# A change to a kernel

A Trainium2 kernel in raw Bass. Each change is traced through the code before it is run; then its result is given, and at the end why.

## The inputs

From the reference program:

~~~python
kernel_name = 'mk_lm_tower_d2_tok_ids256_r4_230e69'
~~~

The reference program's inputs, by name, type and shape:

~~~text
x: int32 [2, 1024]
L0_tok_W: float32 [50257, 64]
L0_attn_Wq: float32 [64, 64]
L0_attn_Wkv: float32 [128, 64]
L0_attn_Wproj: float32 [64, 64]
L0_attn_bproj: float32 [64]
L0_ffn_ln1_w: float32 [64]
L0_ffn_ln2_w: float32 [64]
L0_ffn_wq: float32 [64, 64]
L0_ffn_wk: float32 [32, 64]
L0_ffn_wv: float32 [32, 64]
L0_ffn_wo: float32 [64, 64]
L0_ffn_router_w: float32 [8, 64]
L0_ffn_w1: float32 [8, 170, 64]
L0_ffn_w2: float32 [8, 64, 170]
L0_ffn_w3: float32 [8, 170, 64]
L1_attn_u_w: float32 [192, 64]
L1_attn_u_b: float32 [192]
L1_attn_v_w: float32 [192, 64]
L1_attn_v_b: float32 [192]
L1_attn_o_w: float32 [64, 192]
L1_attn_o_b: float32 [64]
L1_attn_t_w: float32 [64, 64]
L1_attn_t_b: float32 [64]
L1_attn_pos_w: float32 [8, 1]
L1_attn_pos_b: float32 [8]
L1_attn_rpe_lw: float32 [3, 8, 8]
L1_attn_rpe_lb: float32 [3, 8]
L1_attn_out_w: float32 [192, 8]
L1_attn_out_b: float32 [192]
L1_ffn_weight: float32 [64, 64]
L1_ffn_bias: float32 [64]
~~~

## The kernel

This version passes the check below. Parts that the changes do not touch are left out, as marked.

~~~python
from contextlib import ExitStack
import numpy as np
import concourse.bass as bass
from concourse import mybir
F32 = mybir.dt.float32
F32R = mybir.dt.float32r
BF16 = mybir.dt.bfloat16
I32 = mybir.dt.int32
ALU = mybir.AluOpType
ACT = mybir.ActivationFunctionType
AXX = mybir.AxisListType.X
P = 128
B, N, C = 2, 1024, 64
NT = N // P
H1 = 8
NH, NKV, HD = 4, 2, 16
NE, HID = 8, 170
NPAIR = NE // 2
REM = HID - P
D1 = 192
R = 8
LAYERS = 3
L = N // 2
NB = N // L
NW = 3
WINDOW = {(0, 0): 0, (0, 1): 1, (1, 0): 2, (1, 1): 0}
NU = L // 2 // P
NM = L // P
NK = L // P
EARLY_AF = 7
GR = R + 1
NEG = -1.0e30
TERMS_Q = [0, 0, 0, 1, 1, 2]
TERMS_K = [0, 1, 2, 0, 1, 0]
MROW = 16 * len(TERMS_Q)
KROWS = MROW + 3
TOPK_OFF = float(NE)
ROW_CHUNKS = [(hh, i, c) for hh in range(NH) for i in range(NT) for c in range(i // 4 + 1)]
EARLY = 12
WIDE = len(ROW_CHUNKS) + EARLY
def row_bank(n):
    return n % 6 if n < WIDE else n % 2
def row_free(n):
    return n - 5 if n < WIDE + 2 else n - 1
def col_heads(j):
    return [(hh,) for hh in range(NH)] if j < 4 else [(0, 1), (2, 3)]
COL_STEPS = [(j, heads) for j in range(NT) for heads in col_heads(j)]
def col_steps(b, j):
    return b * len(COL_STEPS) + sum(len(col_heads(i)) for i in range(j + 1))
WCOLS = {}
_at = 0
for _n, _w in (("q1", P), ("kv1", 2 * P), ("proj1", P), ("q2", P), ("q2r", P), ("k2", 64), ("k2r", 64), ("v2", 64),
               ("wo2", P), ("v3", 2 * D1), ("u3", 2 * D1), ("o3", 3 * P), ("t3", P), ("w4", P),
               ("bproj", P), ("ub", 2 * D1), ("vb", 2 * D1), ("ob", P), ("tb", P), ("b4", P), ("ln2", P),
               ("ln1", 1), ("mask_c", P), ("mask_k", 16), ("eidx", P)):
    WCOLS[_n] = (_at, _at + _w)
    _at += _w
WTOT = _at
RCOLS = {}
_at = 0
for _n, _w in (("lag", 2 * P), ("ones", P), ("l0", P), ("l1", P), ("l2", P), ("pw", 1), ("pb", 1), ("b0", 1), ("b1", 1),
               ("b2", 1), ("outw", NW * D1), ("alt", NM * 2)):
    RCOLS[_n] = (_at, _at + _w)
    _at += _w
RTOT = _at
ECOLS = {}
# ... lines 67 to 70 left out
ETOT = _at
NSPLIT = ECOLS["rt"][1]
def spread(v, dim, n):
    v = v.unsqueeze(dim)
    shape = list(v.shape)
    shape[dim] = n
    return v.broadcast_to(shape)
def build(nc, idx, emb, pe, wpack, rpack, epack, ident, bfc, rope, tm, tu, tk, scr_q, scr_k, out):
    with ExitStack() as ctx:
        def sb(name, shape, dt=F32):
            return ctx.enter_context(nc.sbuf_tensor(name, shape, dt))
        def sem(name):
            return ctx.enter_context(nc.semaphore(name))
        ps = ctx.enter_context(nc.psum_tensor("ps", [P, 8, 512], F32))
# ... lines 85 to 88 left out
        idt = sb("idt", [P, P])
        bfc_s = sb("bfc_s", [P, 3 * P + B * NPAIR * P], BF16)
        arena = sb("arena", [P, 2 * NT * N])
# ... lines 92 to 97 left out
        xT = sb("xT", [P, N])
        st = sb("st", [P, 12, NT * B])
        rw = sb("rw", [P, 8, NT * B * NE])
        def W(name, lo=0, hi=None):
            a, b = WCOLS[name]
            return w[:, a + lo:(b if hi is None else a + hi)]
        def RP(name):
            a, b = RCOLS[name]
            return rp[:, a:b]
        def E(name, lo=0, hi=None):
            a, b = ECOLS[name]
            return ew[:, a - NSPLIT + lo:(b if hi is None else a + hi) - NSPLIT]
        def EP(piece, name, lo, hi):
            a = ECOLS[name][0]
            return piece[:, a + lo:a + hi]
        mask_ts, mask_st, ident_b = bfc_s[:, 0:P], bfc_s[:, P:2 * P], bfc_s[:, 2 * P:3 * P]
        def selw(b, pr):
            a = 3 * P + (b * NPAIR + pr) * P
            return bfc_s[:, a:a + P]
        def plan(region, *parts):
            at, views = 0, []
            for shape, dt in parts:
                cols = int(np.prod(shape)) // (2 if dt == BF16 else 1)
                v = region[:, at:at + cols]
                at += cols
                v = v if dt == F32 else v.bitcast(dt)
                names = ["a", "b", "c", "d"][:len(shape)]
                if len(shape) > 1:
                    v = v.rearrange("p (%s) -> p %s" % (" ".join(names), " ".join(names)),
                                    **dict(zip(names[1:], shape[1:])))
                views.append(v)
            assert at <= region.shape[1], (at, region.shape)
            return views
        qst, kst, yT, pt = plan(arena, ([B * NH, N], BF16), ([B * NKV, N], BF16), ([B, N], F32), ([2, NH, N], F32))
        _, _, _, pieces_q, pieces_k, e_raw = plan(arena, ([B * NH, N], BF16), ([B * NKV, N], BF16), ([B, N], F32),
                                                  ([3, N], BF16), ([3, N], BF16), ([NSPLIT], F32))
        _, _, rope_s, tm_s = plan(arena, ([B * NH, N], BF16), ([B * NKV, N], BF16), ([2, N], F32), ([2, NM, L], F32))
        fhl, sil, gh, wb, zp_ = plan(arena, ([NT, B, P], F32), ([2, 512], F32), ([2, 3, 512], F32),
                                     ([2, 512], F32), ([2, 512], F32))
        fhl = fhl.rearrange("p j b (q c) -> p j b q c", q=2)
        zacc = (xc[:].rearrange("p j b c -> p (j b c)"), sq[:].rearrange("p j b c -> p (j b c)"))
        us, vs, osp, prd = plan(arena, ([NT, 384], F32), ([NT, 384], F32), ([NB * NK, 2, 384], F32), ([4, 2, 384], F32))
        _, yT3 = plan(arena, ([NT, 384], F32), ([NT, 3, P], F32))
        gt2 = sb("gt2", [P, P])
        af = sb("af", [P, NK, 2, NW, D1])
        afx = sb("afx", [P, 2, NW, D1])
        cbd = sb("cbd", [P, 144])
        tmp = sb("tmp", [P, N])
        va2 = sb("va2", [P, NT, B, NKV, 32])
        mrow = sb("mrow", [32, 3, P], BF16)
        mtmp = sb("mtmp", [32, P])
        unused = sb("unused", [1, 16])
        wst = sb("wst", [P, N], BF16)
        with ExitStack() as experts:
            e_hi, e_lo, xs = (experts.enter_context(nc.sbuf_tensor(n, sh, F32R)) for n, sh in (
                ("e_hi", [P, NSPLIT]), ("e_lo", [P, NSPLIT]), ("xs", [P, B, N])))
        share = sb("share", [P, 2 * NSPLIT + B * N])
        pe_s, va1, kf1, qf1, qr, kr_, gt, rh, geo = plan(
            share, ([NT, C], F32), ([NT, 132], F32), ([NT, B, C], F32), ([N], F32), ([N], F32), ([N], F32),
            ([2, L], F32), ([4, 2 * P], F32), ([2, NM, 32], F32))
        kr = kr_[0:64]
# ... lines 159 to 164 left out
        def S(name):
            if name not in names:
                names[name] = sem(name)
            return names[name]
        def mm(o, l, r, start=True, stop=True, **kw):
            return nc.tensor.matmul(o, l, r, start=start, stop=stop, **kw)
        block = ctx.enter_context(nc.Block())
        @block.sync
        def _(sp):
            sp.dma_start(idx_s[:], idx).then_inc(ld_idx, 16)
            sp.dma_start(rp[:], rpack).then_inc(ld_rp, 16)
            sp.dma_start(idt[:], ident).then_inc(ld_id, 16)
            sp.dma_start(pe_s[:], pe).then_inc(ld_pe, 16)
            sp.dma_start(w[:], wpack).then_inc(ld_w, 16)
# ... lines 179 to 209 left out
        def _(pool):
            def step(ins):
                chain[0] += 1
                ins.then_inc(pool_chain, 1)
                pool.wait_ge(pool_chain, chain[0])
            chain = [0]
            pool.wait_ge(ld_idx, 16)
            for j in range(NT):
                for b in range(B):
                    n = j * B + b
                    nc.gpsimd.indirect_dma_start(
                        xc[:, j, b, :], None, emb,
                        bass.IndirectOffsetOnAxis(ap=idx_s[:, n:n + 1], axis=0)).then_inc(gathered, 16)
            nc.gpsimd.memset(geo[:], 0.0).then_inc(S("geo_zero"), 1)
            pool.wait_ge(S("geo_zero"), 1)
            nc.gpsimd.memset(geo[:, 0, :, 0:NW * GR].rearrange("p q (d n) -> p q d n", n=GR)[:, :, :, R], 2.0).then_inc(S("geo_ones"), 1)
            nc.gpsimd.memset(va1[:, :, P:P + 1], 1.0).then_inc(S("va1_ones"), 1)
            nc.gpsimd.memset(va2[:], 0.0).then_inc(S("va2_zero"), 1)
            pool.wait_ge(S("va2_zero"), 1)
            nc.gpsimd.memset(va2[:, :, :, :, HD:HD + 1], 1.0).then_inc(S("va2_ones"), 1)
            nc.gpsimd.memset(wst[:], 0.0).then_inc(S("wst_zero"), 1)
            pool.wait_ge(S("wst_zero"), 1)
            nc.gpsimd.memset(kst[MROW:KROWS], 1.0).then_inc(S("k_ones"), 1)
            for t in range(4):
                b, hf = t // 2, t % 2
                for pr in range(NPAIR):
                    n = t * NPAIR + pr
                    pool.wait_ge(S("zpair"), n + 1)
                    z = zacc[b][:, hf * 512:(hf + 1) * 512]
                    if pr == 0:
                        nc.gpsimd.tensor_copy(z, zp_[:, n % 2, :]).then_inc(S("zsum"), 1)
                    else:
                        pool.wait_ge(S("zsum"), n)
                        nc.gpsimd.tensor_tensor(z, z, zp_[:, n % 2, :], ALU.add).then_inc(S("zsum"), 1)
            pool.wait_ge(S("uv_silu"), NT)
            nc.gpsimd.tensor_tensor(veo[:, 1, 1], vs[:, 4:6], vs[:, 6:8], ALU.subtract).then_inc(S("odd"), 1)
            for n in range(NB * NK):
                kt, i = n // NB, n % NB
                for o in range(NB):
                    q = NB * n + o
                    pool.wait_ge(S("prd"), q + 1)
                    if i == 0:
                        dst = osp[:, o * NK + kt]
                    else:
                        dst = ssum[:, (kt % 2) * NB + o]
                        if kt >= 2:
                            pool.wait_ge(S("spectra"), NB * (kt - 2) + o + 1)
                    p1, p2 = prd[:, 2 * (q % 2)], prd[:, 2 * (q % 2) + 1]
                    nc.gpsimd.tensor_tensor(dst[:, 0], p1[:, 0], p1[:, 1], ALU.subtract).then_inc(S("part"), 1)
                    nc.gpsimd.tensor_tensor(dst[:, 1], p2[:, 0], p2[:, 1], ALU.add).then_inc(S("part"), 1)
        @block.tensor
        def _(pe):
            def transposes(src, banks, ready, value, done):
                pe.wait_ge(ready, value)
                for j in range(NT):
                    ins = nc.tensor.transpose(ps[:, banks + j // 4, (j % 4) * P:(j % 4 + 1) * P],
                                              src[:, j].rearrange("p b c -> p (b c)"), idt[:])
                    if j % 4 == 3:
                        ins.then_inc(done, 1)
# ... lines 269 to 279 left out
            for c in range(2):
                mm(ps[:, 4 + c], W("q1"), xT[:, c * 512:(c + 1) * 512]).then_inc(S("q1"), 1)
            pe.wait_ge(S("r_act"), LAYERS + 1)
            nc.tensor.transpose(ps[:, 7, 0:P], rh[:, 3, 0:P], idt[:])
            nc.tensor.transpose(ps[:, 7, P:2 * P], rh[:, 3, P:2 * P], idt[:]).then_inc(S("r_T"), 1)
            KVB = (0, 1, 2, 3)
            for j in range(NT):
                mm(ps[:, KVB[j // 2], (j % 2) * 256:(j % 2 + 1) * 256], xT[:, j * P:(j + 1) * P], W("kv1")).then_inc(S("kv1"), 1)
            pe.wait_ge(S("kf1"), 1)
            pe.wait_ge(S("va1"), 1)
# ... lines 290 to 316 left out
            def transfer(n, bank):
                lhs = gt2[:] if n == 2 * NK else gt[:, 1 - n % 2, n // 2 * P:(n // 2 + 1) * P]
                for x in range(2):
                    ins = mm(ps[:, bank + x, 0:288], lhs, RP("outw")[:, x * 288:(x + 1) * 288])
                ins.then_inc(S("afp"), 1)
# ... lines 322 to 386 left out
            def y_transposes(b, bank):
                pe.wait_ge(S("yT%d" % b), 2)
                for j in range(NT):
                    ins = nc.tensor.transpose(ps[:, bank + j // 4, (j % 4) * P:(j % 4 + 1) * P], yT[:, b, j * P:(j + 1) * P], idt[:])
                ins.then_inc(S("yTT"), 1)
# ... lines 392 to 395 left out
            pe.wait_ge(S("max_all"), 1)
            nc.tensor.transpose(ps[0:32, 6, 0:P], rw[:, 0, 0:32], idt[:]).then_inc(S("maxT"), 1)
            for n in range(EARLY // 2, EARLY):
                score_rows(1, n)
# ... lines 400 to 402 left out
            for b in range(B):
                for n, (j, heads) in enumerate(COL_STEPS):
# ... lines 405 to 407 left out
                    if b == 0 and n == len(COL_STEPS) - 2:
                        pe.wait_ge(S("max_all"), 2)
                        nc.tensor.transpose(ps[0:32, 0, 0:P], rw[:, 1, 0:32], idt[:]).then_inc(S("maxT"), 1)
                    if j >= 1 and heads[-1] == 1:
                        weighted(b, j - 1, 0)
# ... lines 413 to 425 left out
            ins.then_inc(S("o2"), 1)
            pe.wait_ge(S("fhl"), 2)
            for b in range(B):
                for j in range(NT):
# ... lines 430 to 442 left out
            z_at = [0]
            def up(t, pr, n3):
                b, hf = t // 2, t % 2
                n = u_at[0]
                u_at[0] += 1
                if n >= 3:
                    pe.wait_ge(S("gated"), n - 2)
                rhs = xs[:, b, hf * 512:(hf + 1) * 512]
                tile = 3 * pr + n3
                for m, name in enumerate(("w1", "w3")):
                    o = ps[:, 2 * (n % 3) + m]
                    mm(o, EP(e_hi, name, tile * P, (tile + 1) * P), rhs, start=True, stop=False)
                    ins = mm(o, EP(e_lo, name, tile * P, (tile + 1) * P), rhs, start=False, stop=True)
                ins.then_inc(S("up"), 1)
            def down(t, pr):
                n = t * NPAIR + pr
                b, hf = t // 2, t % 2
                if n == 0:
                    pe.wait_ge(S("wst"), 3)
                if n >= 1:
                    pe.wait_ge(S("zpair"), n)
                mm(ps[:, 7], selw(b, pr), wst[:, hf * 512:(hf + 1) * 512]).then_inc(S("wbp"), 1)
                pe.wait_ge(S("gated"), 3 * (n + 1))
                o = ps[:, 6]
                for k in range(2):
                    e = 2 * pr + k
                    mm(o[64 * k:64 * k + 64], E("w2m", e * 64, (e + 1) * 64), gh[:, n % 2, k, :], start=True, stop=False,
                       tile_position=(0, 64 * k), skip_group_check=True)
                mm(o, E("w2r", pr * P, (pr + 1) * P), gh[:, n % 2, 2, :], start=False, stop=True,
                   skip_group_check=True).then_inc(S("down"), 1)
            order = [(t, pr) for t in range(4) for pr in range(NPAIR)]
            pe.wait_ge(S("wT_src"), 1)
            for j in range(NT):
                ins = nc.tensor.transpose(ps[0:16, 6 + j // 4, (j % 4) * P:(j % 4 + 1) * P], rw[:, 7, j * 16:(j + 1) * 16], idt[:])
            ins.then_inc(S("wT"), 1)
            for n, (t, pr) in enumerate(order):
                for n3 in range(3):
                    up(t, pr, n3)
                if n >= 1:
                    down(*order[n - 1])
            down(*order[-1])
            pe.wait_ge(S("zsum"), 4 * NPAIR)
            pe.wait_ge(S("gated"), 48)
            for j in range(NT):
                for b in range(B):
                    ins = mm(ps[:, j // 4, (j % 4) * P + b * 64:(j % 4) * P + b * 64 + 64], zacc[b][:, j * P:(j + 1) * P], E("ii"))
            ins.then_inc(S("moe"), 1)
            transposes(x1, 2, S("n3"), 1, S("T3"))
            pe.wait_ge(S("xT3"), 4)
            def uv(n):
                tile = n % NT
                at = (tile // 4) * L + (1 - tile // 2 % 2) * (L // 2) + tile % 2 * P
                bank = 4 + n % 4 if n < NT else tile
                mm(ps[:, bank, 0:384], xT[:, at:at + P], W(("v3", "u3")[n // NT])).then_inc(S("uv"), 1)
            for n in range(2 * NT):
                if 4 <= n < NT:
# ... lines 499 to 523 left out
            def back_transposes(unit):
                for k in range(2):
                    n = 2 * unit + k
                    pe.wait_ge(S("y3"), n + 1)
                    if n >= 2:
                        pe.wait_ge(S("yT3"), n - 1)
                    for c in range(3):
                        ins = nc.tensor.transpose(ps[:, n % 2, c * P:(c + 1) * P],
                                                  y3[:, n % 2, c * P:(c + 1) * P], idt[:])
                    ins.then_inc(S("yTp"), 1)
            def output_projection(blk):
                pe.wait_ge(S("yT3"), 2 * NU * (blk + 1))
                for jj in range(4):
                    n = 2 * (2 * blk + jj - 2) if jj >= 2 else 2 * (2 * blk + 1 - jj) + 1
                    for c in range(3):
                        ins = mm(ps[:, 2 + blk, jj * P:(jj + 1) * P], yT3[:, n, c, :], W("o3", c * P, (c + 1) * P),
                                 start=(c == 0), stop=(c == 2))
                ins.then_inc(S("o3"), 1)
# ... lines 542 to 568 left out
        def _(act):
            chain = [0]
            def step(ins):
                chain[0] += 1
                ins.then_inc(act_chain, 1)
                act.wait_ge(act_chain, chain[0])
            def evac(bank, done_wait, value, out_sem, scale=None):
                act.wait_ge(done_wait, value)
                if scale is None:
                    nc.scalar.copy(xT[:, 0:512], ps[:, bank]).then_inc(out_sem, 1)
                else:
                    nc.scalar.activation(xT[:, 0:512], ps[:, bank], ACT.Copy, scale=scale).then_inc(out_sem, 1)
            loads = [0]
            def next_function(func):
                nc.scalar.activation(unused[:, loads[0]:loads[0] + 1], idt[0:1, 0:1], func).then_inc(S("tables"), 1)
                loads[0] += 1
            act.wait_ge(ld_id, 16)
# ... lines 586 to 601 left out
            act.wait_ge(S("qmin"), 1)
            nc.scalar.activation(qf1[:], tmp[:], ACT.Exp).then_inc(S("qexp"), 1)
            act.wait_ge(S("kmin"), 1)
            nc.scalar.activation(kf1[:], kf1[:], ACT.Exp).then_inc(S("kexp"), 1)
# ... lines 606 to 610 left out
            for s in range(2):
                act.wait_ge(S("gf"), s + 1)
                nc.scalar.copy(gt[:, s], ps[:, 4 + s]).then_inc(S("gt_done"), 1)
            nc.scalar.copy(gt2[:, 1:P], ps[:, 4, 1:P]).then_inc(S("gt_done"), 1)
            act.wait_ge(S("gf"), 3)
            nc.scalar.copy(gt2[:, 0:1], ps[:, 6, 0:1]).then_inc(S("gt_done"), 1)
            def af_copy(n, bank):
                act.wait_ge(S("afp"), n + 1)
                dst = afx[:, 1] if n == 2 * NK else af[:, n // 2, n % 2]
                nc.scalar.copy(dst.rearrange("p d c -> p (d c)").rearrange("p (x c) -> p x c", x=2),
                               ps[:, bank:bank + 2, 0:288]).then_inc(S("af_done"), 1)
# ... lines 622 to 632 left out
            act.wait_ge(S("qrot"), 2)
            nc.scalar.copy(pieces_q[:, 0], qr[:]).then_inc(S("rounded"), 1)
            act.wait_ge(S("qrot"), 3)
            nc.scalar.copy(pieces_k[0:64, 0], kr[:]).then_inc(S("rounded"), 1)
            act.wait_ge(S("rest"), 1)
            nc.scalar.copy(pieces_q[:, 1], tmp[:]).then_inc(S("rounded"), 1)
            act.wait_ge(S("rest"), 2)
            nc.scalar.copy(pieces_k[0:64, 1], qf1[0:64]).then_inc(S("rounded"), 1)
            act.wait_ge(S("v2"), 1)
            act.wait_ge(S("va2_ones"), 1)
# ... lines 643 to 646 left out
            act.wait_ge(S("af_done"), 1)
            nc.scalar.copy(afx[:, 0], af[:, 0, 0]).then_inc(S("af_done"), 1)
            for b in range(B):
                for step_n, (j, heads) in enumerate(COL_STEPS):
# ... lines 651 to 662 left out
                act.wait_ge(S("pv"), (b + 1) * NT)
                nc.scalar.copy(yT[:, b, 0:512], ps[:, 6]).then_inc(S("yT%d" % b), 1)
            next_function(ACT.Sqrt)
            evac(4, S("T2b"), 1, S("xT2b"))
            act.wait_ge(S("var2b"), 1)
            nc.scalar.activation(st[:, 3], st[:, 2], ACT.Sqrt).then_inc(S("rms2b"), 1)
            next_function(ACT.Exp)
            for b in range(B):
                act.wait_ge(S("Te"), 2 * b + 1)
                nc.scalar.copy(xs[:, b, 0:512], ps[:, 2 + 2 * b]).then_inc(S("xs%d" % b), 1)
            act.wait_ge(S("lmax"), 1)
            nc.scalar.activation(rw[:, 1], rw[:, 0], ACT.Exp).then_inc(S("lexp"), 1)
            next_function(ACT.Silu)
            for n in range(16):
                for n3 in range(3):
                    m = 3 * n + n3
                    act.wait_ge(S("up"), m + 1)
                    if m >= 2:
                        act.wait_ge(S("gated"), m - 1)
                    nc.scalar.activation(sil[:, m % 2], ps[:, 2 * (m % 3)], ACT.Silu).then_inc(S("silu"), 1)
                if n >= 1:
                    act.wait_ge(S("wbp"), n)
                    if n >= 3:
                        act.wait_ge(S("zpair"), n - 2)
                    nc.scalar.copy(wb[:, (n - 1) % 2], ps[:, 7]).then_inc(S("wb"), 1)
            act.wait_ge(S("wbp"), 16)
            act.wait_ge(S("zpair"), 14)
            nc.scalar.copy(wb[:, 1], ps[:, 7]).then_inc(S("wb"), 1)
            next_function(ACT.Sqrt)
            act.wait_ge(S("var3"), 1)
            nc.scalar.activation(st[:, 3], st[:, 2], ACT.Sqrt).then_inc(S("std3"), 1)
            next_function(ACT.Silu)
            act.wait_ge(S("T3"), 1)
            nc.scalar.copy(xT[:, 0:L // 2], ps[:, 2, 0:L // 2][:, ::-1]).then_inc(S("xT3"), 1)
            nc.scalar.copy(xT[:, L // 2:L], ps[:, 2, L // 2:L]).then_inc(S("xT3"), 1)
            def y_columns(n):
                act.wait_ge(S("yTp"), n + 1)
                src = ps[:, n % 2, 0:384].rearrange("p (c t) -> p c t", c=3)
                nc.scalar.copy(yT3[:, n], src[:, :, ::-1] if n % 2 else src).then_inc(S("yT3"), 1)
            for n in range(2 * NT):
                act.wait_ge(S("uv_read"), n + 1)
# ... lines 704 to 706 left out
            for unit in range(NB * NU):
                act.wait_ge(S("inv"), unit + 1)
                if unit >= 1:
                    act.wait_ge(S("inv_read"), unit)
                nc.scalar.copy(tmp[:, 0:384], ps[:, 4 + 2 * (unit % 2), 0:384]).then_inc(S("inv_even"), 1)
                for k in range(2):
                    if unit >= 1:
# ... lines 714 to 727 left out
        def _(dve):
            V = nc.vector
            chain = [0]
            def step(ins):
                chain[0] += 1
                ins.then_inc(dve_chain, 1)
                dve.wait_ge(dve_chain, chain[0])
            def evac(bank, done_wait, value, out_sem, scale=None):
                dve.wait_ge(done_wait, value)
                if scale is None:
                    V.tensor_copy(xT[:, 512:N], ps[:, bank]).then_inc(out_sem, 1)
                else:
                    V.tensor_scalar(xT[:, 512:N], ps[:, bank], scale, None, ALU.mult).then_inc(out_sem, 1)
            def per_token(v):
                return spread(v, 2, C)
            def flat3(t):
                return t[:].rearrange("p j b c -> p (j b) c")
            def flat2(t):
                return t[:].rearrange("p j b c -> p (j b c)")
            def centre(var_sem):
                step(V.tensor_reduce(st[:, 0], flat3(h), AXX, ALU.add))
                step(V.tensor_scalar(st[:, 0], st[:, 0], 1.0 / C, None, ALU.mult))
                step(V.tensor_tensor(flat3(xc), flat3(h), per_token(st[:, 0]), ALU.subtract))
                step(V.tensor_tensor(flat2(sq), flat2(xc), flat2(xc), ALU.mult))
                step(V.tensor_reduce(st[:, 1], flat3(sq), AXX, ALU.add))
                step(V.tensor_scalar(st[:, 1], st[:, 1], 1.0 / C, None, ALU.mult))
                V.tensor_scalar(st[:, 2], st[:, 1], 1e-5, None, ALU.add).then_inc(var_sem, 1)
            def weigh(n):
                dve.wait_ge(S("wb"), n + 1)
                dve.wait_ge(S("down"), n + 1)
                if n >= 2:
                    dve.wait_ge(S("zsum"), n - 1)
                V.tensor_tensor(zp_[:, n % 2], ps[:, 6], wb[:, n % 2], ALU.mult).then_inc(S("zpair"), 1)
            dve.wait_ge(ld_rp, 16)
            def square(i):
                dve.wait_ge(S("r_h"), i + 1)
                if i >= 1:
                    dve.wait_ge(S("r_ss"), i)
                V.tensor_tensor(rh[:, 1], rh[:, 0], rh[:, 0], ALU.mult).then_inc(S("r_sq"), 1)
            def normalise(i):
                dve.wait_ge(S("r_rms"), i + 1)
                step(V.tensor_scalar(rh[:, 2], rh[:, 2], 1e-8, None, ALU.add))
                step(V.reciprocal(rh[:, 2], rh[:, 2]))
                V.scalar_tensor_tensor(out=rh[:, 3], in0=rh[:, 0], scalar=0.0, in1=rh[:, 2], op0=ALU.max,
                                       op1=ALU.mult).then_inc(S("r_act"), 1)
# ... lines 773 to 791 left out
            qps = ps[:, 4:6].rearrange("p a t -> p (a t)")
            V.tensor_scalar(tmp[:], qps, 0.0, None, ALU.min).then_inc(S("qmin"), 1)
            dve.wait_ge(S("r_T"), 1)
            dve.wait_ge(S("geo_ones"), 1)
            step(V.tensor_copy(rh[:, 1], ps[:, 7, 0:2 * P]))
            for d in range(NW):
                plus, minus = (rh[:, 1, (2 * d + sd) * 32:(2 * d + sd + 1) * 32].rearrange("p (q r) -> p q r", r=R)
                               for sd in range(2))
                V.tensor_tensor(geo[:, 0, :, d * GR:d * GR + R], plus, minus, ALU.add).then_inc(S("geo_done"), 1)
                V.tensor_tensor(geo[:, 1, :, d * GR:d * GR + R], plus, minus, ALU.subtract).then_inc(S("geo_done"), 1)
            dve.wait_ge(S("kv1"), NT)
            kps = ps[:, 0:4].rearrange("p a (g k c) -> p (a g) k c", g=4, k=2)[:, :, 0, :]
# ... lines 804 to 811 left out
            V.tensor_tensor(cbd[:, 0:P], ps[:, 6, 0:P], W("mask_c"), ALU.mult).then_inc(S("cbd"), 1)
            V.tensor_scalar(cbd[:, P:144], W("mask_k"), ps[:, 6, P:P + 1], None, ALU.mult).then_inc(S("cbd"), 1)
# ... lines 814 to 840 left out
            dve.wait_ge(S("qk2"), 2)
            V.tensor_tensor(tmp[:], ps[:, 6:8].rearrange("p a t -> p (a t)"), rope_s[:, 1], ALU.mult).then_inc(S("qrot"), 1)
            dve.wait_ge(S("qrot"), 1)
            V.tensor_tensor(qr[:], qr[:], tmp[:], ALU.add).then_inc(S("qrot"), 1)
            dve.wait_ge(S("qrot"), 2)
            dve.wait_ge(S("qk2"), 4)
            step(V.tensor_tensor(kr[:], ps[0:64, 0:2].rearrange("p a t -> p (a t)"), rope_s[0:64, 0], ALU.mult))
            V.tensor_tensor(tmp[0:64], ps[0:64, 2:4].rearrange("p a t -> p (a t)"), rope_s[0:64, 1], ALU.mult).then_inc(S("krot"), 1)
            dve.wait_ge(S("krot"), 1)
            V.tensor_tensor(kr[:], kr[:], tmp[0:64], ALU.add).then_inc(S("qrot"), 1)
            dve.wait_ge(S("qrot"), 3)
            for n, (x, pcs, t) in enumerate(((qr[:], pieces_q, tmp[:]), (kr[:], pieces_k[0:64], qf1[0:64]))):
                dve.wait_ge(S("rounded"), n + 1)
                V.tensor_tensor(t, x, pcs[:, 0], ALU.subtract).then_inc(S("rest"), 1)
            for n, (pcs, t) in enumerate(((pieces_q, tmp[:]), (pieces_k[0:64], qf1[0:64]))):
                dve.wait_ge(S("rounded"), n + 3)
                V.tensor_tensor(pcs[:, 2], t, pcs[:, 1], ALU.subtract).then_inc(S("k_pieces"), 1)
            dve.wait_ge(S("k_pieces"), 2)
            dve.wait_ge(ld_e, 32)
            dve.wait_ge(S("af_done"), 2 * NK + 2)
            V.tensor_copy(e_hi[:], e_raw).then_inc(S("e_split"), 1)
            dve.wait_ge(S("e_split"), 1)
            V.tensor_tensor(e_lo[:], e_raw, e_hi[:].bitcast(F32), ALU.subtract).then_inc(S("e_split"), 1)
            def maxima(b):
                mx = rw[:, b, 0:32]
                m2 = rw[:, 2 + b, 0:32]
                for n, (hh, i, c) in enumerate(ROW_CHUNKS):
# ... lines 868 to 870 left out
                    dst = (mx if c == 0 else m2)[:, hh * NT + i:hh * NT + i + 1]
                    V.tensor_reduce(dst, ps[:, row_bank(n), 0:wd], AXX, ALU.max).then_inc(S("max_read"), 1)
                at = (b + 1) * len(ROW_CHUNKS)
                dve.wait_ge(S("max_read"), at)
# ... lines 875 to 884 left out
                step(V.tensor_copy(mrow[:, 1], mtmp[:]))
                V.tensor_tensor(mrow[:, 2], mtmp[:], mrow[:, 1], ALU.subtract).then_inc(S("max_pieces"), 1)
            maxima(0)
            maxima(1)
# ... lines 889 to 911 left out
            lo = fhl[:, :, :, 1, :].rearrange("p j b c -> p (j b) c")
            V.tensor_copy(hi.bitcast(F32R), flat3(xc)).then_inc(S("fhl"), 1)
            dve.wait_ge(S("fhl"), 1)
            V.tensor_tensor(lo, flat3(xc), hi, ALU.subtract).then_inc(S("fhl"), 1)
            step(V.tensor_tensor(flat2(h), flat2(h), flat2(x1), ALU.add))
            for b in range(B):
                dve.wait_ge(S("Te"), 2 * b + 2)
                V.tensor_copy(xs[:, b, 512:N], ps[:, 3 + 2 * b]).then_inc(S("xs%d" % b), 1)
            g3 = lambda k: rw[:, k].rearrange("p (g e) -> p g e", e=NE)
            each = lambda v: spread(v, 2, NE)
            dve.wait_ge(S("logits"), 1)
            lg = ps[:, 6, 0:P].rearrange("p (g e) -> p g e", e=NE)
            eidx = W("eidx").rearrange("p (g e) -> p g e", e=NE)
            step(V.tensor_reduce(st[:, 5], lg, AXX, ALU.max))
            V.tensor_tensor(g3(0), lg, each(st[:, 5]), ALU.subtract).then_inc(S("lmax"), 1)
            dve.wait_ge(S("lexp"), 1)
            step(V.tensor_reduce(st[:, 6], g3(1), AXX, ALU.add))
            step(V.reciprocal(st[:, 6], st[:, 6]))
            step(V.tensor_tensor(g3(2), g3(1), each(st[:, 6]), ALU.mult))
            step(V.tensor_copy(g3(3), g3(2)))
            for k in range(2):
                step(V.tensor_reduce(st[:, 7 + k], g3(3), AXX, ALU.max))
                step(V.tensor_tensor(g3(4), g3(3), each(st[:, 7 + k]), ALU.is_equal))
                step(V.scalar_tensor_tensor(out=g3(4), in0=g3(4), scalar=-TOPK_OFF, in1=eidx, op0=ALU.mult, op1=ALU.add))
                step(V.tensor_reduce(st[:, 9], g3(4), AXX, ALU.min))
                step(V.tensor_scalar(st[:, 9], st[:, 9], TOPK_OFF, None, ALU.add))
                step(V.tensor_tensor(g3(5 + k), eidx, each(st[:, 9]), ALU.is_equal))
                if k == 0:
                    step(V.scalar_tensor_tensor(out=g3(3), in0=g3(5), scalar=-2.0, in1=g3(3), op0=ALU.mult, op1=ALU.add))
            step(V.tensor_tensor(st[:, 7], st[:, 7], st[:, 8], ALU.add))
            step(V.tensor_scalar(st[:, 7], st[:, 7], 1e-9, None, ALU.add))
            step(V.reciprocal(st[:, 7], st[:, 7]))
            step(V.tensor_tensor(g3(5), g3(5), g3(6), ALU.add))
            step(V.tensor_tensor(g3(5), g3(5), g3(2), ALU.mult))
            V.tensor_tensor(g3(7), g3(5), each(st[:, 7]), ALU.mult).then_inc(S("wT_src"), 1)
            dve.wait_ge(S("wT"), 1)
            dve.wait_ge(S("wst_zero"), 1)
            wps = ps[0:16, 6:8].rearrange("p a t -> p (a t)")
            V.tensor_copy(wst[0:16], wps).then_inc(S("wst"), 1)
            dve.wait_ge(S("wst"), 1)
            step(V.tensor_tensor(tmp[0:16], wps, wst[0:16], ALU.subtract))
            V.tensor_copy(wst[32:48], tmp[0:16]).then_inc(S("wst"), 1)
            dve.wait_ge(S("wst"), 2)
            step(V.tensor_copy(tmp[32:48], wst[32:48]))
            step(V.tensor_copy(xT[0:16], tmp[32:48]))
            V.tensor_tensor(wst[64:80], tmp[0:16], xT[0:16], ALU.subtract).then_inc(S("wst"), 1)
            for n in range(16):
                for n3 in range(3):
                    m = 3 * n + n3
                    dve.wait_ge(S("silu"), m + 1)
                    if n >= 2 and n3 == 0:
                        dve.wait_ge(S("down"), n - 1)
                    V.tensor_tensor(gh[:, n % 2, n3], ps[:, 2 * (m % 3) + 1], sil[:, m % 2], ALU.mult).then_inc(S("gated"), 1)
                if n >= 1:
                    weigh(n - 1)
            weigh(15)
            dve.wait_ge(S("moe"), 1)
            step(V.tensor_tensor(flat2(h), flat2(h), ps[:, 0:2].rearrange("p a t -> p (a t)"), ALU.add))
            centre(S("var3"))
            dve.wait_ge(S("std3"), 1)
            step(V.reciprocal(st[:, 4], st[:, 3]))
            V.tensor_tensor(flat3(x1), flat3(xc), per_token(st[:, 4]), ALU.mult).then_inc(S("n3"), 1)
            dve.wait_ge(S("T3"), 2)
            V.tensor_copy(xT[:, L:L + L // 2], ps[:, 3, 0:L // 2][:, ::-1]).then_inc(S("xT3"), 1)
            V.tensor_copy(xT[:, L + L // 2:N], ps[:, 3, L // 2:L]).then_inc(S("xT3"), 1)
            dve.wait_ge(S("xT3"), 4)
            V.tensor_copy(st[:, 8], st[:, 4]).then_inc(S("T3_read"), 1)
            def uv_bias(n):
                dve.wait_ge(S("uv"), n + 1)
                bank = 4 + n % 4 if n < NT else n % NT
                dst = (vs if n < NT else us)[:, n % NT]
                V.tensor_tensor(dst, ps[:, bank, 0:384], W("vb" if n < NT else "ub"), ALU.add).then_inc(S("uv_read"), 1)
            for n in range(2 * NT):
                uv_bias(n)
            dve.wait_ge(S("uv_silu"), NT)
            V.tensor_tensor(veo[:, 0, 0], vs[:, 0:2], vs[:, 2:4], ALU.add).then_inc(S("even"), 1)
            V.tensor_tensor(veo[:, 1, 0], vs[:, 0:2], vs[:, 2:4], ALU.subtract).then_inc(S("even"), 1)
            V.tensor_tensor(veo[:, 0, 1], vs[:, 4:6], vs[:, 6:8], ALU.add).then_inc(S("even"), 1)
            def spectra(kt, o):
                q = NB * (NB * kt + 1) + o
                dve.wait_ge(S("part"), 2 * (q + 1))
                V.tensor_tensor(osp[:, o * NK + kt], osp[:, o * NK + kt], ssum[:, (kt % 2) * NB + o],
                                ALU.add).then_inc(S("spectra"), 1)
            dve.wait_ge(S("af_done"), 2 * NK + 2)
            for n in range(NB * NK):
                kt, i = n // NB, n % NB
                dve.wait_ge(S("spec"), n + 1)
                pcs = ps[:, 2 * (n % 4):2 * (n % 4) + 2, 0:384].rearrange("p s (b c) -> p s b c", b=B)
# ... lines 1000 to 1019 left out
            for unit in range(NB * NU):
# ... lines 1021 to 1024 left out
                step(V.tensor_tensor(y3[:, 0], tmp[:, 0:384], odd, ALU.add))
                V.tensor_tensor(y3[:, 1], tmp[:, 0:384], odd, ALU.subtract).then_inc(S("inv_read"), 1)
                dve.wait_ge(S("inv_read"), unit + 1)
                at = 4 * (unit // NU) + unit % NU
                V.tensor_tensor(y3[:, 0], y3[:, 0], us[:, at], ALU.mult).then_inc(S("y3"), 1)
                V.tensor_tensor(y3[:, 1], y3[:, 1], us[:, at + NU], ALU.mult).then_inc(S("y3"), 1)
            dve.wait_ge(S("o3"), 2)
            V.tensor_tensor(flat2(xc), flat2(xc), ps[:, 2:4].rearrange("p a t -> p (a t)"), ALU.subtract).then_inc(S("d3"), 1)
            evac(5, S("T3b"), 2, S("xT3b"))
            dve.wait_ge(S("t3"), 1)
# ... lines 1035 to 1038 left out
            step(V.tensor_tensor(flat2(sq), flat2(xc), flat2(xc), ALU.mult))
            V.tensor_reduce(st[:, 2], flat3(sq), AXX, ALU.add).then_inc(S("var3b"), 1)
            dve.wait_ge(S("rms3b"), 1)
            step(V.tensor_scalar(st[:, 3], st[:, 3], 1e-8, None, ALU.add))
# ... lines 1043 to 1055 left out
def positions():
    pos = np.arange(N, dtype=np.float32)[:, None]
    d = np.arange(C)
    inv = np.power(np.float32(10000.0), -((d - d % 2).astype(np.float32) / np.float32(C))).astype(np.float32)
    ang = (pos * inv).astype(np.float32).astype(np.float64)
    pe = np.where(d % 2 == 0, np.sin(ang), np.cos(ang)).astype(np.float32)
    return np.ascontiguousarray(pe.reshape(NT, P, C).transpose(1, 0, 2))
def rope_tables():
    inv = (1.0 / 10000.0 ** (np.arange(0, HD, 2, dtype=np.float32) / HD)).astype(np.float32)
    f = np.outer(np.arange(N, dtype=np.float32), inv).astype(np.float32)
    emb = np.concatenate([f, f], -1)
    sign = np.where(np.arange(HD) < HD // 2, -1.0, 1.0).astype(np.float32)
    t = np.stack([np.tile(np.cos(emb).T, (P // HD, 1)), np.tile((np.sin(emb) * sign).T, (P // HD, 1))], 1)
    return np.ascontiguousarray(t.astype(np.float32))
def fourier_tables():
    m, k = np.arange(L)[:, None], np.arange(L)[None, :]
    u = np.arange(L // 2)[:, None] + 0.5
    ph = 2 * np.pi * ((m * k) % (2 * L)) / (2 * L)
    tm = np.stack([np.cos(ph), np.sin(ph)])
    tm[:, 0] *= 0.5
    pu = 2 * np.pi * np.mod(u * k, 2 * L) / (2 * L)
    tu = np.stack([np.cos(pu), np.sin(pu)])
    tu[1, :, 0] = np.sin(np.pi * u[:, 0])
    wk = np.where(k == 0, 1.0, 2.0) / (2 * L)
    tk = (tu * wk).transpose(0, 2, 1)
    alt = np.repeat(np.where(np.arange(L) % 2 == 0, 1.0, -1.0)[:, None], 2, 1)
    alt[0] *= 0.5
    lay = lambda t, n: np.ascontiguousarray(t.reshape(2, n, P, -1).transpose(0, 2, 1, 3).astype(np.float32))
    return (lay(tm, NM), lay(tu, NU), lay(tk, NK),
            alt.reshape(NM, P, 2).transpose(1, 0, 2).reshape(P, -1).astype(np.float32))
def kernel(**inputs):
# ... lines 1087 to 1091 left out
    def twice(m):
        k, n = m.shape
        o = np.zeros((2 * k, 2 * n), f32)
        o[:k, :n] = m
        o[k:, n:] = m
        return o
    rot = np.concatenate([np.arange(HD // 2, HD), np.arange(HD // 2)])
    turned = lambda m: m.reshape(-1, HD, C)[:, rot].reshape(-1, C)
    wp = np.zeros((P, WTOT), f32)
    def put(name, m):
        lo, hi = WCOLS[name]
        wp[:m.shape[0], lo:hi] = m.reshape(m.shape[0], -1)
    rows = lambda v, n=1: np.broadcast_to(np.tile(v, n)[None], (P, v.size * n))
# ... lines 1105 to 1122 left out
    put("ob", rows(a["L1_attn_o_b"], 2))
    put("tb", rows(a["L1_attn_t_b"], 2))
    put("b4", rows(a["L1_ffn_bias"], 2))
    put("ln2", rows(a["L0_ffn_ln2_w"], 2))
    put("ln1", np.tile(a["L0_ffn_ln1_w"], 2)[:, None])
    hd = np.arange(P) // 8
    put("mask_c", (hd[:, None] == hd[None, :]).astype(f32))
    put("mask_k", (hd[:, None] == np.arange(16)[None, :]).astype(f32))
    put("eidx", np.broadcast_to(np.tile(np.arange(NE) + NE, 16).astype(f32)[None], (P, P)))
    tm, tu, tk, alt = fourier_tables()
    rp = np.zeros((P, RTOT), f32)
    def rput(name, m):
        lo, hi = RCOLS[name]
        rp[:, lo:hi] = m
    groups = P // R
    side = np.arange(L, dtype=f32).reshape(NM, P)
    lag = np.zeros((2 * groups, P), f32)
    lag[:NW * 2 * NM] = np.concatenate([mid + sign * side for mid in (0, L, -L) for sign in (1, -1)])
    rput("lag", np.repeat(lag, R, 0).reshape(2, P, P).transpose(1, 0, 2).reshape(P, 2 * P))
    g = np.arange(P) // R
    rput("ones", (g[:, None] == g[None, :]).astype(f32))
    for i in range(LAYERS):
# ... lines 1145 to 1148 left out
        rput("b%d" % i, np.tile(a["L1_attn_rpe_lb"][i], groups)[:, None])
    rput("pw", np.tile(a["L1_attn_pos_w"][:, 0], groups)[:, None])
    rput("pb", np.tile(a["L1_attn_pos_b"], groups)[:, None])
# ... lines 1152 to 1161 left out
        for pr in range(NPAIR):
# ... lines 1163 to 1172 left out
    for pr in range(NPAIR):
# ... lines 1174 to 1183 left out
        for pr in range(NPAIR):
# ... lines 1185 to 1193 left out
    args = {n: nc.dram_tensor(n, v.shape, mybir.dt.from_np(v.dtype), kind="ExternalInput").ap() for n, v in arrays.items()}
    args["scr_q"] = nc.dram_tensor("scr_q", (3, P, N), BF16, kind="Internal").ap()
    args["scr_k"] = nc.dram_tensor("scr_k", (3, 64, N), BF16, kind="Internal").ap()
    args["out"] = nc.dram_tensor("out", (P, NT * B * C), F32, kind="ExternalOutput").ap()
# ... lines 1198 to 1202 left out
~~~

## The check

Each version is built for the chip and then run in the instruction-level simulator with its race detector on. The run must end, and the outputs must be finite and agree with the reference within bounds. A version can fail by a data race, a semaphore race, a deadlock, NaN or inf, wrong values, a read of memory that it has not written, or a refusal by the build. The simulator fills memory that was never written with NaN and refuses most reads of bytes that still belong to an earlier tile.

## Change 1, to the kernel above

~~~diff
--- before.py
+++ after.py
@@ -35,6 +35,13 @@
 MROW = 16 * len(TERMS_Q)
 KROWS = MROW + 3
 TOPK_OFF = float(NE)
+LAG = 4
+GSLOTS = LAG + 1
+ALL_PAIRS = 4 * NPAIR
+DOWNS = [[] if n < LAG else [m for m in range(2 * (n - LAG) - 1, 2 * (n - LAG) + 1) if 0 <= m < n] if n < 2 * LAG
+         else [n - 1] for n in range(ALL_PAIRS)]
+DOWNS[-1].append(ALL_PAIRS - 1)
+assert sum(DOWNS, []) == list(range(ALL_PAIRS))
 ROW_CHUNKS = [(hh, i, c) for hh in range(NH) for i in range(NT) for c in range(i // 4 + 1)]
 EARLY = 12
 WIDE = len(ROW_CHUNKS) + EARLY
@@ -52,7 +59,7 @@
 for _n, _w in (("q1", P), ("kv1", 2 * P), ("proj1", P), ("q2", P), ("q2r", P), ("k2", 64), ("k2r", 64), ("v2", 64),
                ("wo2", P), ("v3", 2 * D1), ("u3", 2 * D1), ("o3", 3 * P), ("t3", P), ("w4", P),
                ("bproj", P), ("ub", 2 * D1), ("vb", 2 * D1), ("ob", P), ("tb", P), ("b4", P), ("ln2", P),
-               ("ln1", 1), ("mask_c", P), ("mask_k", 16), ("eidx", P)):
+               ("ln1", 1), ("mask_c", P), ("mask_k", 16), ("eidx", P), ("enum", P)):
     WCOLS[_n] = (_at, _at + _w)
     _at += _w
 WTOT = _at
@@ -132,7 +139,7 @@
         _, _, _, pieces_q, pieces_k, e_raw = plan(arena, ([B * NH, N], BF16), ([B * NKV, N], BF16), ([B, N], F32),
                                                   ([3, N], BF16), ([3, N], BF16), ([NSPLIT], F32))
         _, _, rope_s, tm_s = plan(arena, ([B * NH, N], BF16), ([B * NKV, N], BF16), ([2, N], F32), ([2, NM, L], F32))
-        fhl, sil, gh, wb, zp_ = plan(arena, ([NT, B, P], F32), ([2, 512], F32), ([2, 3, 512], F32),
+        fhl, sil, gh, wb, zp_ = plan(arena, ([NT, B, P], F32), ([2, 512], F32), ([GSLOTS, 3, 512], F32),
                                      ([2, 512], F32), ([2, 512], F32))
         fhl = fhl.rearrange("p j b (q c) -> p j b q c", q=2)
         zacc = (xc[:].rearrange("p j b c -> p (j b c)"), sq[:].rearrange("p j b c -> p (j b c)"))
@@ -146,6 +153,7 @@
         va2 = sb("va2", [P, NT, B, NKV, 32])
         mrow = sb("mrow", [32, 3, P], BF16)
         mtmp = sb("mtmp", [32, P])
+        wpc = sb("wpc", [P, NT, 3, 32], BF16)
         unused = sb("unused", [1, 16])
         wst = sb("wst", [P, N], BF16)
         with ExitStack() as experts:
@@ -229,6 +237,8 @@
             nc.gpsimd.memset(va2[:, :, :, :, HD:HD + 1], 1.0).then_inc(S("va2_ones"), 1)
             nc.gpsimd.memset(wst[:], 0.0).then_inc(S("wst_zero"), 1)
             pool.wait_ge(S("wst_zero"), 1)
+            nc.gpsimd.memset(wpc[:], 0.0).then_inc(S("wpc_zero"), 1)
+            pool.wait_ge(S("wpc_zero"), 1)
             nc.gpsimd.memset(kst[MROW:KROWS], 1.0).then_inc(S("k_ones"), 1)
             for t in range(4):
                 b, hf = t // 2, t % 2
@@ -458,7 +468,7 @@
                 n = t * NPAIR + pr
                 b, hf = t // 2, t % 2
                 if n == 0:
-                    pe.wait_ge(S("wst"), 3)
+                    pe.wait_ge(S("wst"), 1)
                 if n >= 1:
                     pe.wait_ge(S("zpair"), n)
                 mm(ps[:, 7], selw(b, pr), wst[:, hf * 512:(hf + 1) * 512]).then_inc(S("wbp"), 1)
@@ -466,21 +476,22 @@
                 o = ps[:, 6]
                 for k in range(2):
                     e = 2 * pr + k
-                    mm(o[64 * k:64 * k + 64], E("w2m", e * 64, (e + 1) * 64), gh[:, n % 2, k, :], start=True, stop=False,
+                    mm(o[64 * k:64 * k + 64], E("w2m", e * 64, (e + 1) * 64), gh[:, n % GSLOTS, k, :], start=True, stop=False,
                        tile_position=(0, 64 * k), skip_group_check=True)
-                mm(o, E("w2r", pr * P, (pr + 1) * P), gh[:, n % 2, 2, :], start=False, stop=True,
+                mm(o, E("w2r", pr * P, (pr + 1) * P), gh[:, n % GSLOTS, 2, :], start=False, stop=True,
                    skip_group_check=True).then_inc(S("down"), 1)
             order = [(t, pr) for t in range(4) for pr in range(NPAIR)]
-            pe.wait_ge(S("wT_src"), 1)
-            for j in range(NT):
-                ins = nc.tensor.transpose(ps[0:16, 6 + j // 4, (j % 4) * P:(j % 4 + 1) * P], rw[:, 7, j * 16:(j + 1) * 16], idt[:])
-            ins.then_inc(S("wT"), 1)
             for n, (t, pr) in enumerate(order):
+                downs = list(DOWNS[n])
                 for n3 in range(3):
                     up(t, pr, n3)
-                if n >= 1:
-                    down(*order[n - 1])
-            down(*order[-1])
+                if n == LAG - 1:
+                    pe.wait_ge(S("wpc"), 3)
+                    for j in range(NT):
+                        ins = mm(ps[0:96, 6 + j // 4, (j % 4) * P:(j % 4 + 1) * P], wpc[:, j].rearrange("p q e -> p (q e)"), ident_b)
+                    ins.then_inc(S("wT"), 1)
+                for m in downs:
+                    down(*order[m])
             pe.wait_ge(S("zsum"), 4 * NPAIR)
             pe.wait_ge(S("gated"), 48)
             for j in range(NT):
@@ -673,21 +684,22 @@
             act.wait_ge(S("lmax"), 1)
             nc.scalar.activation(rw[:, 1], rw[:, 0], ACT.Exp).then_inc(S("lexp"), 1)
             next_function(ACT.Silu)
-            for n in range(16):
+            for n in range(ALL_PAIRS):
                 for n3 in range(3):
                     m = 3 * n + n3
                     act.wait_ge(S("up"), m + 1)
                     if m >= 2:
                         act.wait_ge(S("gated"), m - 1)
                     nc.scalar.activation(sil[:, m % 2], ps[:, 2 * (m % 3)], ACT.Silu).then_inc(S("silu"), 1)
-                if n >= 1:
-                    act.wait_ge(S("wbp"), n)
-                    if n >= 3:
-                        act.wait_ge(S("zpair"), n - 2)
-                    nc.scalar.copy(wb[:, (n - 1) % 2], ps[:, 7]).then_inc(S("wb"), 1)
-            act.wait_ge(S("wbp"), 16)
-            act.wait_ge(S("zpair"), 14)
-            nc.scalar.copy(wb[:, 1], ps[:, 7]).then_inc(S("wb"), 1)
+                if n == LAG - 1:
+                    act.wait_ge(S("wT"), 1)
+                    act.wait_ge(S("wst_zero"), 1)
+                    nc.scalar.copy(wst[0:96], ps[0:96, 6:8].rearrange("p a t -> p (a t)")).then_inc(S("wst"), 1)
+                for d in DOWNS[n]:
+                    act.wait_ge(S("wbp"), d + 1)
+                    if d >= 2:
+                        act.wait_ge(S("zpair"), d - 1)
+                    nc.scalar.copy(wb[:, d % 2], ps[:, 7]).then_inc(S("wb"), 1)
             next_function(ACT.Sqrt)
             act.wait_ge(S("var3"), 1)
             nc.scalar.activation(st[:, 3], st[:, 2], ACT.Sqrt).then_inc(S("std3"), 1)
@@ -924,47 +936,56 @@
             eidx = W("eidx").rearrange("p (g e) -> p g e", e=NE)
             step(V.tensor_reduce(st[:, 5], lg, AXX, ALU.max))
             V.tensor_tensor(g3(0), lg, each(st[:, 5]), ALU.subtract).then_inc(S("lmax"), 1)
+            gates = [0]
+            def gate():
+                m = gates[0]
+                gates[0] += 1
+                n, n3 = m // 3, m % 3
+                dve.wait_ge(S("silu"), m + 1)
+                if n >= GSLOTS and n3 == 0:
+                    dve.wait_ge(S("down"), n - GSLOTS + 1)
+                V.tensor_tensor(gh[:, n % GSLOTS, n3], ps[:, 2 * (m % 3) + 1], sil[:, m % 2], ALU.mult).then_inc(S("gated"), 1)
+            eidx, enum = (W(k).rearrange("p (g e) -> p g e", e=NE) for k in ("eidx", "enum"))
             dve.wait_ge(S("lexp"), 1)
             step(V.tensor_reduce(st[:, 6], g3(1), AXX, ALU.add))
             step(V.reciprocal(st[:, 6], st[:, 6]))
             step(V.tensor_tensor(g3(2), g3(1), each(st[:, 6]), ALU.mult))
-            step(V.tensor_copy(g3(3), g3(2)))
             for k in range(2):
-                step(V.tensor_reduce(st[:, 7 + k], g3(3), AXX, ALU.max))
-                step(V.tensor_tensor(g3(4), g3(3), each(st[:, 7 + k]), ALU.is_equal))
+                probs = g3(2 + k)
+                step(V.tensor_reduce(st[:, 7 + k], probs, AXX, ALU.max))
+                step(V.tensor_tensor(g3(4), probs, each(st[:, 7 + k]), ALU.is_equal))
+                gate()
                 step(V.scalar_tensor_tensor(out=g3(4), in0=g3(4), scalar=-TOPK_OFF, in1=eidx, op0=ALU.mult, op1=ALU.add))
                 step(V.tensor_reduce(st[:, 9], g3(4), AXX, ALU.min))
-                step(V.tensor_scalar(st[:, 9], st[:, 9], TOPK_OFF, None, ALU.add))
-                step(V.tensor_tensor(g3(5 + k), eidx, each(st[:, 9]), ALU.is_equal))
+                gate()
+                step(V.tensor_tensor(g3(5 + k), enum, each(st[:, 9]), ALU.is_equal))
                 if k == 0:
-                    step(V.scalar_tensor_tensor(out=g3(3), in0=g3(5), scalar=-2.0, in1=g3(3), op0=ALU.mult, op1=ALU.add))
+                    step(V.scalar_tensor_tensor(out=g3(3), in0=g3(5), scalar=-2.0, in1=g3(2), op0=ALU.mult, op1=ALU.add))
+                    gate()
             step(V.tensor_tensor(st[:, 7], st[:, 7], st[:, 8], ALU.add))
             step(V.tensor_scalar(st[:, 7], st[:, 7], 1e-9, None, ALU.add))
+            gate()
             step(V.reciprocal(st[:, 7], st[:, 7]))
             step(V.tensor_tensor(g3(5), g3(5), g3(6), ALU.add))
+            gate()
             step(V.tensor_tensor(g3(5), g3(5), g3(2), ALU.mult))
-            V.tensor_tensor(g3(7), g3(5), each(st[:, 7]), ALU.mult).then_inc(S("wT_src"), 1)
-            dve.wait_ge(S("wT"), 1)
-            dve.wait_ge(S("wst_zero"), 1)
-            wps = ps[0:16, 6:8].rearrange("p a t -> p (a t)")
-            V.tensor_copy(wst[0:16], wps).then_inc(S("wst"), 1)
-            dve.wait_ge(S("wst"), 1)
-            step(V.tensor_tensor(tmp[0:16], wps, wst[0:16], ALU.subtract))
-            V.tensor_copy(wst[32:48], tmp[0:16]).then_inc(S("wst"), 1)
-            dve.wait_ge(S("wst"), 2)
-            step(V.tensor_copy(tmp[32:48], wst[32:48]))
-            step(V.tensor_copy(xT[0:16], tmp[32:48]))
-            V.tensor_tensor(wst[64:80], tmp[0:16], xT[0:16], ALU.subtract).then_inc(S("wst"), 1)
-            for n in range(16):
-                for n3 in range(3):
-                    m = 3 * n + n3
-                    dve.wait_ge(S("silu"), m + 1)
-                    if n >= 2 and n3 == 0:
-                        dve.wait_ge(S("down"), n - 1)
-                    V.tensor_tensor(gh[:, n % 2, n3], ps[:, 2 * (m % 3) + 1], sil[:, m % 2], ALU.mult).then_inc(S("gated"), 1)
-                if n >= 1:
-                    weigh(n - 1)
-            weigh(15)
+            step(V.tensor_tensor(g3(7), g3(5), each(st[:, 7]), ALU.mult))
+            gate()
+            dve.wait_ge(S("wpc_zero"), 1)
+            pieces_w = [wpc[:, :, q, 0:B * NE] for q in range(3)]
+            w16, r16 = (rw[:, k].rearrange("p (j e) -> p j e", e=B * NE) for k in (7, 0))
+            V.tensor_copy(pieces_w[0], w16).then_inc(S("wpc"), 1)
+            dve.wait_ge(S("wpc"), 1)
+            step(V.tensor_tensor(r16, w16, pieces_w[0], ALU.subtract))
+            gate()
+            V.tensor_copy(pieces_w[1], r16).then_inc(S("wpc"), 1)
+            dve.wait_ge(S("wpc"), 2)
+            V.tensor_tensor(pieces_w[2], r16, pieces_w[1], ALU.subtract).then_inc(S("wpc"), 1)
+            for n in range(ALL_PAIRS):
+                while gates[0] < 3 * (n + 1):
+                    gate()
+                for d in DOWNS[n]:
+                    weigh(d)
             dve.wait_ge(S("moe"), 1)
             step(V.tensor_tensor(flat2(h), flat2(h), ps[:, 0:2].rearrange("p a t -> p (a t)"), ALU.add))
             centre(S("var3"))
@@ -981,12 +1002,14 @@
                 bank = 4 + n % 4 if n < NT else n % NT
                 dst = (vs if n < NT else us)[:, n % NT]
                 V.tensor_tensor(dst, ps[:, bank, 0:384], W("vb" if n < NT else "ub"), ALU.add).then_inc(S("uv_read"), 1)
-            for n in range(2 * NT):
+            for n in range(NT + 4):
                 uv_bias(n)
             dve.wait_ge(S("uv_silu"), NT)
             V.tensor_tensor(veo[:, 0, 0], vs[:, 0:2], vs[:, 2:4], ALU.add).then_inc(S("even"), 1)
             V.tensor_tensor(veo[:, 1, 0], vs[:, 0:2], vs[:, 2:4], ALU.subtract).then_inc(S("even"), 1)
             V.tensor_tensor(veo[:, 0, 1], vs[:, 4:6], vs[:, 6:8], ALU.add).then_inc(S("even"), 1)
+            for n in range(NT + 4, 2 * NT):
+                uv_bias(n)
             def spectra(kt, o):
                 q = NB * (NB * kt + 1) + o
                 dve.wait_ge(S("part"), 2 * (q + 1))
@@ -1129,6 +1152,7 @@
     put("mask_c", (hd[:, None] == hd[None, :]).astype(f32))
     put("mask_k", (hd[:, None] == np.arange(16)[None, :]).astype(f32))
     put("eidx", np.broadcast_to(np.tile(np.arange(NE) + NE, 16).astype(f32)[None], (P, P)))
+    put("enum", np.broadcast_to(np.tile(np.arange(NE), 16).astype(f32)[None], (P, P)))
     tm, tu, tk, alt = fourier_tables()
     rp = np.zeros((P, RTOT), f32)
     def rput(name, m):
~~~

### Trace

1. Hunks in order.
 - Constants: `LAG`, `GSLOTS`, `ALL_PAIRS`, `DOWNS`, plus an assert.
 - `WCOLS` gains `enum`, 128 columns.
 - `gh` grows from 2 to 5 slots in `arena`, which shifts `wb` and `zp_`.
 - New `wpc`, [P,8,3,32] BF16.
 - Pool: zeroes `wpc`, with semaphore `wpc_zero`.
 - PE: `down` waits `wst` 1 and indexes `gh` by `GSLOTS`. The `wT_src` wait is gone. The weight transposes become matmuls into banks 6 and 7 after pair 3's ups, and downs follow `DOWNS`.
 - ACT: copies banks 6 and 7 to `wst`, and schedules `wb` by `DOWNS`.
 - DVE: `gate()` is interleaved with top-k, `enum` replaces an add, and the bf16 pieces are built in `wpc`.
 - DVE: the last four `uv_bias` calls move behind the `even` instructions.
 - Host: fills `enum`.

2. `DOWNS` by hand. n=0..3 give []. n=4 gives range(-1,1), filtered to [0]. n=5 gives [1,2], n=6 [3,4], n=7 [5,6], n=8 [7], and so on to n=15 with [14] plus the appended 15. The concatenation is 0..15, so the assert holds.

3. Arena layout in fp32 columns: `fhl` 0..2048, `sil` to 3072, `gh` 5*3*512=7680 to 10752, `wb` to 11776, `zp_` to 12800. The arena has 16384, so `plan` accepts it. The new range covers `yT` (6144..8192), part of `pt` (from 8192) and `e_raw` (from 11264). Can a late reader still hold those bytes? `e_raw` is read only for `e_split`, before `maxima`. `pt` and `yT` are read by PE earlier in its program, and the first `gate` waits for `silu`, hence for `up`. The Trainium skill's page on TensorE says matmuls complete in program order, so those reads are finished. `fhl`, still live for the transposes, keeps its columns. No listed view of the arena is live above 8192 in this phase.

4. Space: `wpc` takes 768*2=1536 bytes and `enum` 512. Several allocations and `ECOLS` are left out, so no total can be formed; growth is 2 KiB.

5. Removed `wT_src` wait. It had held the ups behind all the routing work. Do ups now hit live banks 0..5 or an unfinished `xs`? Banks 2..5 are read by the `xs0`/`xs1` copies, and `up` reads `xs`. The PE lines between `fhl` and `up` are left out. Ups follow them in queue order, and the semaphores `xs0` and `xs1` have no printed waiter. Printed lines show no unguarded access, though they do not prove the guard. DVE's logits reads use bank 6, which ups never write.

6. Can the start deadlock? Gates before the third `wpc` increment: three for k=0, two for k=1, then after the 1e-9 add, after `g3(5)+g3(6)`, after `g3(7)`, and after `r16`: 9 in all. Gate 8 needs `silu` 9, hence up index 8, which needs `gated` 6. PE reaches up 11 needing `gated` 9, exactly met before the last pieces. It then waits `wpc` 3, which needs no further up. ACT's silu 11 needs `gated` 10; DVE gives that in its final loop after the pieces, without needing `wT`. ACT then meets `wT` 1 and copies `wst`. Nothing waits in a circle.

7. Middle trips.
 - n=4: ups 12..14 need `gated` 10..12, and DVE has reached 12 with no down. Gate 12 needs silu 12, issued after the `wst` copy. PE then runs down(0) on `wst` 1 and `gated` 3. ACT copies `wb[0]` on `wbp` 1, and DVE runs weigh(0).
 - n=5: gate 15 waits `down` 1, already issued. down(1) waits `zpair` 1. down(2) waits `zpair` 2, from weigh(1), which needs `wb` 2 and `down` 2, both available. ACT's d=2 waits `zpair` 1.
 - n=7: gate 21 waits `down` 3, done in trip 5.
 - n=15: downs 14 and 15; ACT's d=15 waits `zpair` 14, freeing slot 1 from weigh(13).
 All three engines use the same order: three items, then the downs.

8. Slot safety. Pair n writes `gh[n % 5]` and waits `down` n-4, covering down(n-5), the slot's previous reader. `sil[m%2]` still waits `gated` m-1. Bank 7 is rewritten by down(n) only after `zpair` n, which implies `wb` n, so ACT has read it; bank 6 was read by weigh(n-1). For n=0, `wst` 1 proves ACT has read both banks. `zp_` still waits `zsum`.

9. New matmul. Stationary `wpc[:, j]` is [128,96] BF16, moving `ident_b` [128,128] BF16, output `ps[0:96, 6+j//4, 128 columns]` in fp32. Does dtype or an unwritten byte break it? Both operands are BF16, and the output starts at partition 0 inside one bank. Pool zeroed all of `wpc`, and DVE waits `wpc_zero` before writing columns 0:16. Every group is start and stop at once, so clearing the bank's bits loses no partial sum. Bank 6's logits were read by DVE before `wpc` 3.

10. Values in `wst`. Output rows are 32q+e, so pieces land on rows 0:16, 32:48 and 64:80 as before, with zeros between. Each is already BF16, so the identity product and ACT's narrowing copy are exact. Rows 96:128 stay zero from the memset, which ACT waits for through `wst_zero`. The sources `w16` and `r16` are [P,8,16] views of `rw` 7 and 0, matching `pieces_w`. ACT's read of `rw` 0 finished at `lexp`.

11. Top-k. A maximum gives -8+(e+8)=e, others at least 8. The minimum is the expert number, and comparing with `enum` = 0..7 matches what adding 8 and comparing with `eidx` did. `g3(3)` is now first written at k=0 from `g3(2)` and read at k=1 as `g3(2 + k)`. The final normaliser reads slots 7 and 8 as before.

12. RAW on DVE: every routing value is followed by `step` or a `wpc` wait before use. An intervening `gate` touches only PSUM, `sil` and `gh`. The Trainium skill's Vector page warns that its drain does not make a read-after-write safe; here the semaphores do. Pieces 0 and 1 are waited through `wpc` 1 and 2.

13. `uv_bias` split. DVE issues 0..11, waits `uv_silu` 8, writes `veo`, then issues 12..15. ACT gets its first eight from `uv_read` 1..8, so the wait can be met. Can spectra matmuls overwrite uv banks unread? Tiles 12..15 sit in banks 4..7, and spectra n=2 and 3 use those banks. `even` formerly implied all sixteen reads, and now only twelve. Spectra 0 and 1 use banks 0..3, whose reads (8..11) still precede `even`. The PE waits for banks 4..7 are in left-out lines, so no fault is established.

14. Weighing. The schedules, slots and arithmetic close. The riskiest new access is the gate's write into reused `gh[n % GSLOTS]`, closed by `dve.wait_ge(S("down"), n - GSLOTS + 1)`. Residual risk lies in the unseen PE waits for spectra banks and before the first up, which would show as a race. The forecast is a pass.

Verdict before the run: it passes the check (chance of passing: 77 in 100).

### Result

The version passed the check.

## Why change 1 passed

A near version failed with a data race:

~~~text
RaceCondition: Serialization hazard (Pool instruction with Q7 core 6 writing SBUF partitions 96-111 then Pool instruction with Q7 core 0 writing SBUF partitions 96-111): the earlier instruction is Pool instruction #27 and engine Pool is only synchronized with Pool instructions through #26 when the current instruction issues; two Q7 cores both reading, or both writing, the same 16 SBUF partitions at the same time can corrupt data and hang the Pool engine (seen on trn2 hardware). Make the Pool engine wait for the earlier instruction's completion before it issues the current one.
Earlier instruction:
[cut]
~~~

From that version to this one:

~~~diff
--- before.py
+++ after.py
@@ -239,4 +239,5 @@
             pool.wait_ge(S("wst_zero"), 1)
             nc.gpsimd.memset(wpc[:], 0.0).then_inc(S("wpc_zero"), 1)
+            pool.wait_ge(S("wpc_zero"), 1)
             nc.gpsimd.memset(kst[MROW:KROWS], 1.0).then_inc(S("k_ones"), 1)
             for t in range(4):
~~~

The easiest place to break was Pool's queue. The change puts `nc.gpsimd.memset(wpc[:], 0.0)` directly before `nc.gpsimd.memset(kst[MROW:KROWS], 1.0)`. By the settled rule, Q7 cores are counted from the operand's start partition. `wpc[:]` starts at 0, so core 6 writes partitions 96-111. `MROW` is 16*6 = 96 and `KROWS` is 99, so the `kst` memset starts at 96 and its core 0 serves partitions 96-111. Different cores therefore write one 16-partition group.

The added `pool.wait_ge(S("wpc_zero"), 1)` makes Pool wait for the first memset before issuing the second. The near version lacks only that line. Its message names core 6, then core 0, both writing 96-111, with synchronization only through #26 while the earlier instruction is #27. The tie to these two memsets follows from the one-line difference, since the instruction text is cut.

The rule comes from the message: two cores must not both read or both write the same 16 partitions at once. The GPSIMD page adds that program order does not hold the cores together. Before the change, `pool.wait_ge(S("wst_zero"), 1)` stood between the `wst` and `kst` memsets and protected the same pair of starts. The old wait still stands, but now before the `wpc` memset, so it cannot cover that one.

The trace in hindsight. The forecast was right, but no step examined the Pool hazard. Step 1 recorded only "zeroes `wpc`, with semaphore `wpc_zero`", and step 9 used the zeroing for data alone. Step 14 chose the reuse of `gh` as the riskiest access; that closes, because pair n waits for `down` n-4, which covers down(n-5). Steps 2, 6, 7 and 8 carried the forecast, and their recounts hold: 9 gates before the third `wpc` increment, and downs 0 to 15 in order. Steps 5 and 13 rested on left-out PE lines before the first up and before the spectra. The pass settles both doubts for the simulator's check; the chip was not run.

To carry over. When a Pool memset is inserted before another Pool instruction that starts at a different partition, map the Q7 cores from each start and check that a completion wait for the new instruction stands between them; a wait on the earlier neighbour does not cover it.
